# A change to a kernel

A Trainium2 kernel in Tile for eight cores. Each change is traced through the code before it is run; then its result is given, and at the end why.

## The inputs

From the reference program:

~~~python
kernel_name = 'mk_adj_preln_d2_adj_128_656e69'
~~~

The reference program's inputs, by name, type and shape, before any split over the cores:

~~~text
x: bfloat16 [16, 1024, 128]
adj: bfloat16 [16, 1024, 1024]
nodemask: bfloat16 [16, 1024]
L0_gnn_weight: bfloat16 [4, 128, 128]
L0_gnn_w_ih: bfloat16 [4, 384, 128]
L0_gnn_w_hh: bfloat16 [4, 384, 128]
L0_gnn_b_ih: bfloat16 [4, 384]
L0_gnn_b_hh: bfloat16 [4, 384]
L1_gnn_W: bfloat16 [4, 128, 128]
L1_gnn_b: bfloat16 [4, 128]
L1_gnn_gamma: bfloat16 [4, 128]
L1_gnn_beta: bfloat16 [4, 128]
~~~

## The kernel

This version passes the check below.

~~~python
from concourse import mybir
from concourse.libnrt import (
    PhysicalAddress,
    get_dma_mask_from_physical,
    logical_to_physical_core_id,
)
BF = mybir.dt.bfloat16
F32 = mybir.dt.float32
ACT = mybir.ActivationFunctionType
ALU = mybir.AluOpType
EPS = 1e-5
NTOT = 16384.0
def input_shard_spec():
    c = ("core_a", "core_b", "hbm")
    return {"x": (c, None, None), "adj": (c, None, None), "nodemask": (c, None)}
def kernel(tc, ins, outs):
    nc = tc.nc
    out = outs[0]
    x, adj, nodemask = ins["x"], ins["adj"], ins["nodemask"]
    v, s_, pe, gp, sp = nc.vector, nc.scalar, nc.tensor, nc.gpsimd, nc.sync
    with (
        tc.sbuf_pool(name="const", bufs=1) as cp,
        tc.sbuf_pool(name="work", bufs=2) as wp,
        tc.sbuf_pool(name="state", bufs=4) as hp,
        tc.tile_pool(name="dram", bufs=1, space=mybir_dram()) as dp,
        tc.psum_pool(name="psA", bufs=2) as psA,
        tc.psum_pool(name="psG", bufs=1) as psG,
        tc.psum_pool(name="psT", bufs=2) as psT,
    ):
        E = mybir.EngineType
        xs = [cp.tile([128, 8, 128], BF, name=f"x{b}") for b in range(2)]
        xr = [cp.tile([128, 8, 128], BF, name=f"xr{b}") for b in range(2)]
        A = [cp.tile([128, 8, 1024], BF, name=f"A{b}") for b in range(2)]
        AT = [cp.tile([128, 8, 1024], BF, name=f"AT{b}") for b in range(2)]
        wn = [cp.tile([128, 3, 128], BF, name=f"wn{j}") for j in range(2)]
        w0n = cp.tile([128, 128], BF, name="w0n")
        rows = cp.tile([36, 128], BF, name="rows")
        wT = {nm: cp.tile([128, 4, 384], BF, name=f"{nm}T") for nm in ("w_ih", "w_hh")}
        W0T = cp.tile([128, 4, 128], BF, name="W0T")
        W1 = cp.tile([128, 4, 128], BF, name="W1")
        bbc = cp.tile([128, 384], BF, name="bbc")
        maskb = cp.tile([128, 2, 1024], BF, name="maskb")
        def load_x(b):
            for h in range(2):
                sp.dma_start(
                    out=xs[b][:, h * 4 : h * 4 + 4, :],
                    in_=x[b, h * 512 : (h + 1) * 512, :].rearrange("(k p) c -> p k c", p=128),
                )
        def load_A(b, hf, k):
            sp.dma_start(
                out=A[b][:, k : k + 4, hf * 512 : (hf + 1) * 512],
                in_=adj[b, k * 128 : (k + 4) * 128, hf * 512 : (hf + 1) * 512].rearrange("(k p) n -> p k n", p=128),
            )
        def load_AT(i):
            sp.dma_start(out=AT[i // 8][:, i % 8, :],
                         in_=adj[i // 8, :, (i % 8) * 128 : (i % 8 + 1) * 128], transpose=True)
        with tc.manual_schedule(engines={E.SP}):
            load_x(0)
            load_A(0, 0, 0)
            sp.dma_start(out=wn[0][:], in_=ins["L0_gnn_w_ih"][0].rearrange("(g p) d -> p g d", p=128))
            sp.dma_start(out=w0n[:], in_=ins["L0_gnn_weight"][0])
            sp.dma_start(out=wn[1][:], in_=ins["L0_gnn_w_hh"][0].rearrange("(g p) d -> p g d", p=128))
            load_A(0, 0, 4)
            load_x(1)
            load_A(0, 1, 0)
            load_A(0, 1, 4)
            for hf in range(2):
                for k in (0, 4):
                    load_A(1, hf, k)
        ident = cp.tile([128, 128], BF, name="ident")
        identf = cp.tile([128, 128], F32, name="identf")
        ones = cp.tile([128, 128], F32, name="ones")
        gp.memset(ones[:], 1.0)
        gp.affine_select(out=identf[:], in_=ones[:], compare_op=ALU.is_equal, fill=0.0, base=0,
                         pattern=[[-1, 128]], channel_multiplier=1)
        gp.dma_start(out=rows[0:12, :], in_=ins["L0_gnn_b_ih"][:, :].rearrange("l (g p) -> (l g) p", p=128))
        gp.dma_start(out=rows[12:24, :], in_=ins["L0_gnn_b_hh"][:, :].rearrange("l (g p) -> (l g) p", p=128))
        gp.dma_start(out=rows[24:28, :], in_=ins["L1_gnn_gamma"][:, :])
        gp.dma_start(out=rows[28:32, :], in_=ins["L1_gnn_beta"][:, :])
        gp.dma_start(out=rows[32:36, :], in_=ins["L1_gnn_b"][:, :])
        mhalf = cp.tile([128, 4], F32, name="mhalf")
        gp.memset(mhalf[:], -0.5)
        epsT = cp.tile([128, 1], F32, name="epsT")
        v.memset(epsT[:], EPS)
        dummy = cp.tile([128, 1], F32, name="dummy")
        dummy2 = cp.tile([128, 1], F32, name="dummy2")
        al = [cp.tile([128, 8, 12 if i == 3 else 8], F32, name=f"al{i}") for i in range(4)]
        gp.memset(al[3][:], 0.0)
        hNt = [[cp.tile([128, 8, 132], BF, name=f"hN{b}{j}") for j in range(2)] for b in range(2)]
        for b in range(2):
            for j in range(2):
                gp.memset(hNt[b][j][:, :, 128:129], 1.0)
        def gq(q):
            return A[q // 2][:].rearrange("p k n -> p (k n)")[:, (q % 2) * 3584 : (q % 2 + 1) * 3584].rearrange(
                "p (r e) -> p r e", r=7
            )
        class LN:
            def __init__(self, src, dst4, use_sqrt, ndve, late=False):
                self.late = late
                self.src, self.dst, self.use_sqrt, self.nact = src, dst4, use_sqrt, 4 - ndve
                self.mv = wp.tile([128, 4, 2], F32, name="lnmv")
                self.rs = wp.tile([128, 4], F32, name="lnrs")
                self.nm = wp.tile([128, 4], F32, name="lnnm")
            def stats(self):
                st = wp.tile([128, 4, 6], F32, name="lnst")
                for k in range(4):
                    v.bn_stats(out=st[:, k, :], in_=self.src(k))
                for k in range(4):
                    v.bn_aggr(out=self.mv[:, k, :], in_=st[:, k, :])
                if not self.late:
                    self.stats2()
            def stats2(self):
                if self.use_sqrt:
                    self.sd = wp.tile([128, 4], F32, name="lnsd")
                    s_.activation(self.sd[:], self.mv[:, :, 1], ACT.Sqrt, bias=epsT[:])
                else:
                    v.tensor_scalar(self.rs[:], self.mv[:, :, 1], EPS, None, ALU.add)
                    gp.tensor_tensor(self.rs[:], self.rs[:], mhalf[:], ALU.pow)
            def scale(self):
                if self.use_sqrt:
                    v.reciprocal(self.rs[:], self.sd[:])
                v.scalar_tensor_tensor(out=self.nm[:], in0=self.mv[:, :, 0], scalar=-1.0, in1=self.rs[:],
                                       op0=ALU.mult, op1=ALU.mult)
            def apply(self):
                rs, nm, na = self.rs, self.nm, self.nact
                for k in range(na):
                    s_.activation(self.dst[:, k, :], self.src(k), ACT.Relu, bias=nm[:, k : k + 1], scale=rs[:, k : k + 1])
                for k in range(na, 4):
                    v.tensor_scalar(self.dst[:, k, :], self.src(k), rs[:, k : k + 1], nm[:, k : k + 1], ALU.mult, ALU.add)
                if na < 4:
                    v.tensor_scalar(self.dst[:, na:, :], self.dst[:, na:, :], 0.0, None, ALU.max)
        def a_mm(p, lhs, rhs, hf, ks):
            for k in ks:
                pe.matmul(p[:], lhs[:, k, 0:128], rhs[:, k, hf * 512 : (hf + 1) * 512], start=(k == 0), stop=(k == 7))
        hT = [None, None]
        hNd = [None, None]
        cols = cp.tile([128, 36], F32, name="cols")
        brz = cp.tile([128, 12], F32, name="brz")
        nb = cp.tile([128, 384], BF, name="nb")
        weff = cp.tile([128, 4, 384], BF, name="weff")
        hz = [cp.tile([128, 1024], BF, name=f"hz{b}") for b in range(2)]
        nz = [cp.tile([128, 1024], BF, name=f"nz{b}") for b in range(2)]
        hmT = [cp.tile([128, 1024], BF, name=f"hmT{b}") for b in range(2)]
        hN = [hNt[0][0], hNt[1][0]]
        degc = cp.tile([128, 16], F32, name="degc")
        degb = cp.tile([128, 2048], F32, name="degb")
        def make_weff(l):
            p = psT.tile([128, 512], F32, name="pt")
            pe.matmul(p[:, 0:384], W0T[:, l, :], wT["w_ih"][:, l, :], start=True, stop=True)
            s_.copy(weff[:, l, :], p[:, 0:384])
        def input_ln(b, ndve):
            hNd[b] = hp.tile([128, 8, 128], BF, name=f"hNd{b}", bufs=2)
            return [LN(lambda k, h=h: xs[b][:, h * 4 + k, :], hNd[b][:, h * 4 : h * 4 + 4, :], b == 0, ndve[h])
                    for h in range(2)]
        def input_T(b, h, evac):
            if b == 0:
                p = psT.tile([128, 512], F32, name="pt")
            else:
                p = psG.tile([128, 512], F32, name=("px", "ph")[h])
            for kk in range(4):
                pe.matmul(p[:, kk * 128 : (kk + 1) * 128], hNd[b][:, h * 4 + kk, :], ident[:], start=True, stop=True)
            evac(hT[b][:, h * 512 : (h + 1) * 512], p[:])
        def weights0(j):
            nm = ("w_ih", "w_hh")[j]
            p = psG.tile([128, 512], F32, name=("pr", "pz")[j])
            for g in range(3):
                pe.matmul(p[:, g * 128 : (g + 1) * 128], wn[j][:, g, :], ident[:], start=True, stop=True)
            if j == 0:
                pe.matmul(p[:, 384:512], w0n[:], ident[:], start=True, stop=True)
                s_.copy(W0T[:, 0, :], p[:, 384:512])
            (s_.copy if j == 0 else v.tensor_copy)(wT[nm][:, 0, :], p[:, 0:384])
        def biases():
            if True:
                pc = psT.tile([128, 512], F32, name="pt")
                pe.matmul(pc[:, 0:36], rows[:], ident[0:36, 0:36], start=True, stop=True)
                s_.copy(cols[:], pc[:, 0:36])
                v.tensor_add(brz[:], cols[:, 0:12], cols[:, 12:24])
        class Gate:
            def __init__(self, b, l, hf, mT, hnew, hNnew):
                self.b, self.l, self.hf, self.mT, self.hnew, self.hNnew = b, l, hf, mT, hnew, hNnew
                self.sl = slice(hf * 512, (hf + 1) * 512)
                self.h = hT[b]
            def mm(self):
                wi, wh = weff[:, self.l, :], wT["w_hh"][:, self.l, :]
                h, sl, mT = self.h, self.sl, self.mT
                self.pr = psG.tile([128, 512], F32, name="pr")
                self.pz = psG.tile([128, 512], F32, name="pz")
                if self.hf == 1 and self.b == 1 and self.l == 3:
                    self.px = psA.tile([128, 512], F32, name="pa")
                    self.ph = psA.tile([128, 512], F32, name="pa")
                elif self.hf == 0:
                    self.px = psG.tile([128, 512], F32, name="px")
                    self.ph = psG.tile([128, 512], F32, name="ph")
                else:
                    self.px = psT.tile([128, 512], F32, name="pt")
                    self.ph = psT.tile([128, 512], F32, name="pt")
                pe.matmul(self.pr[:], wh[:, 0:128], h[:, sl], start=True, stop=False)
                pe.matmul(self.pr[:], wi[:, 0:128], mT[:], start=False, stop=True)
                pe.matmul(self.ph[:], wh[:, 256:384], h[:, sl], start=True, stop=True)
                pe.matmul(self.px[:], wi[:, 256:384], mT[:], start=True, stop=True)
                pe.matmul(self.pz[:], wh[:, 128:256], h[:, sl], start=True, stop=False)
                pe.matmul(self.pz[:], wi[:, 128:256], mT[:], start=False, stop=True)
            def r(self):
                l = self.l
                self.rt = wp.tile([128, 512], BF, name="r")
                s_.activation(self.rt[:], self.pr[:], ACT.Sigmoid, bias=brz[:, l * 3 : l * 3 + 1])
            def t(self):
                l = self.l
                self.tt = wp.tile([128, 512], F32, name="t")
                v.scalar_tensor_tensor(out=self.tt[:], in0=self.ph[:], scalar=cols[:, 12 + l * 3 + 2 : 12 + l * 3 + 3],
                                       in1=self.rt[:], op0=ALU.add, op1=ALU.mult)
                v.tensor_add(self.tt[:], self.tt[:], self.px[:])
            def z(self):
                l = self.l
                self.zt = wp.tile([128, 512], BF, name="z")
                s_.activation(self.zt[:], self.pz[:], ACT.Sigmoid, bias=brz[:, l * 3 + 1 : l * 3 + 2])
            def n(self):
                l = self.l
                self.nt = wp.tile([128, 512], BF, name="n")
                s_.activation(self.nt[:], self.tt[:], ACT.Tanh, bias=cols[:, l * 3 + 2 : l * 3 + 3])
            def blend(self):
                b, sl, n, hf = self.b, self.sl, self.nt, self.hf
                d = wp.tile([128, 512], BF, name="d")
                v.tensor_sub(d[:], self.h[:, sl], n[:])
                v.tensor_mul(d[:], self.zt[:], d[:])
                v.tensor_add(self.hnew[:, sl], n[:], d[:])
                sp.dma_start(out=self.hNnew[:, hf * 4 : hf * 4 + 4, :], in_=self.hnew[:, sl], transpose=True)
            def pre(self, e=v):
                b, sl = self.b, self.sl
                zm = wp.tile([128, 512], BF, name="zm")
                self.c = wp.tile([128, 512], BF, name="cm")
                e.tensor_tensor(zm[:], self.zt[:], maskb[:, b, sl], ALU.mult)
                e.tensor_tensor(hz[b][:, sl], self.h[:, sl], zm[:], ALU.mult)
                e.tensor_tensor(self.c[:], maskb[:, b, sl], zm[:], ALU.subtract)
            def post(self):
                v.tensor_mul(nz[self.b][:, self.sl], self.nt[:], self.c[:])
        def bnd_T(b, hf):
            p = psT.tile([128, 512], F32, name="pt")
            pe.matmul(p[:], ident[:], xs[b][:, hf * 4 : hf * 4 + 4, :].rearrange("p k c -> p (k c)"), start=True, stop=False)
            for src in (hz, nz):
                for kk in range(4):
                    k = hf * 4 + kk
                    pe.matmul(p[:, kk * 128 : (kk + 1) * 128], src[b][:, k * 128 : (k + 1) * 128], ident[:],
                              start=False, stop=(src is nz and kk == 3))
            return LN(lambda k: p[:, k * 128 : (k + 1) * 128], hN[b][:, hf * 4 : hf * 4 + 4, 0:128], b == 1,
                      4 if b == 0 and hf == 1 else 0, b == 1)
        def rowsum(i, on_act):
            b, k = i // 8, i % 8
            if on_act:
                junk = wp.tile([128, 1024], BF, name="junka")
                s_.activation(junk[:], A[b][:, k, :], ACT.Copy, scale=-1.0, accum_out=degc[:, i : i + 1])
            else:
                junk = wp.tile([128, 1024], BF, name="junk")
                v.tensor_scalar(junk[:], A[b][:, k, :], -1.0, 0.0, ALU.mult, ALU.add, accum_out=degc[:, i : i + 1])
        def deg_finish():
            pd = psT.tile([128, 512], F32, name="pt")
            pe.matmul(pd[0:16, 0:128], degc[:], identf[:], start=True, stop=True)
            degr = cp.tile([16, 128], F32, name="degr")
            v.tensor_copy(degr[:], pd[0:16, 0:128])
            degd = dp.tile([16, 128], F32, name="degd")
            sp.dma_start(out=degd[:], in_=degr[:])
            sp.dma_start(out=degb[:], in_=degd[:].flatten().partition_broadcast(128))
        def evac_m(hf, p):
            m = wp.tile([128, 512], BF, name=f"mT{hf}")
            s_.copy(m[:], p[:])
            return m
        def step(b, l, nsum, nAT, hooks={}, pas=None):
            hook = lambda nm: hooks[nm]() if nm in hooks else None
            if pas is not None:
                m0 = evac_m(0, pas[0])
                a_mm(pas[1], hNd[b], A[b], 1, range(8))
            else:
                pas = [psA.tile([128, 512], F32, name="pa") for _ in range(2)]
                a_mm(pas[0], hNd[b], A[b], 0, range(8))
                m0 = evac_m(0, pas[0])
                if nsum > 0:
                    rowsum(cnt[0], True)
                    cnt[0] += 1
                a_mm(pas[1], hNd[b], A[b], 1, range(4))
                if b == 0:
                    make_weff(l)
                hook("m")
                hook("a")
                a_mm(pas[1], hNd[b], A[b], 1, range(4, 7))
                hook("a2")
                a_mm(pas[1], hNd[b], A[b], 1, [7])
            hnew = hNnew = None
            if l < 3:
                hnew = hp.tile([128, 1024], BF, name=f"hT{b}", bufs=2)
                hNnew = hp.tile([128, 8, 128], BF, name=f"hNd{b}", bufs=2)
            g0 = Gate(b, l, 0, m0, hnew, hNnew)
            g0.mm()
            m1 = evac_m(1, pas[1])
            hook("g0")
            g1 = Gate(b, l, 1, m1, hnew, hNnew)
            g0.r()
            g0.z()
            hook("t0")
            g0.t()
            if l == 3:
                g1.mm()
                if b == 0:
                    g0.pre()
                g1.r()
                hook("z0")
                if b == 1:
                    g0.pre(gp)
                g1.t()
                g0.n()
                hook("n0")
                g1.z()
                g0.post()
                g1.n()
                g1.pre()
                g1.post()
                for j in range(nsum - 1):
                    rowsum(cnt[0], False)
                    cnt[0] += 1
                return
            g1.mm()
            g1.r()
            hook("t1")
            g1.t()
            g0.n()
            g1.z()
            hook("n0")
            g0.blend()
            g1.n()
            hook("n1")
            g1.blend()
            for j in range(nsum - 1 if l > 0 else nsum):
                rowsum(cnt[0], False)
                cnt[0] += 1
            for _ in range(nAT):
                load_AT(cnt[1])
                cnt[1] += 1
            if l < 3:
                hT[b] = hnew
                hNd[b] = hNnew
        cnt = [0, 0]
        with tc.manual_schedule(engines={E.PE, E.Activation, E.DVE, E.SP, E.Pool}):
            wz = cp.tile([128, 512], BF, name="wz")
            v.memset(wz[:], 0.0)
            pw = psG.tile([128, 512], F32, name="ph")
            for _ in range(12):
                pe.matmul(pw[:], wz[:, 0:128], wz[:], start=True, stop=True)
            v.tensor_copy(ident[:], identf[:])
            pas = [psA.tile([128, 512], F32, name="pa") for _ in range(2)]
            lns = input_ln(0, (2, 4))
            hT[0] = hp.tile([128, 1024], BF, name="hT0", bufs=2)
            lns[0].stats()
            lns[0].scale()
            lns[0].apply()
            a_mm(pas[0], hNd[0], A[0], 0, range(4))
            lns[1].stats()
            input_T(0, 0, s_.copy)
            weights0(0)
            s_.activation(dummy[:], W0T[:, 0, 0:1], ACT.Sigmoid, scale=0.0)
            lns[1].scale()
            lns[1].apply()
            weights0(1)
            make_weff(0)
            a_mm(pas[0], hNd[0], A[0], 0, range(4, 8))
            m0 = evac_m(0, pas[0])
            lns = input_ln(1, (2, 2))
            lns[0].stats()
            input_T(0, 1, v.tensor_copy)
            biases()
            hnew = hp.tile([128, 1024], BF, name="hT0", bufs=2)
            hNnew = hp.tile([128, 8, 128], BF, name="hNd0", bufs=2)
            g0 = Gate(0, 0, 0, m0, hnew, hNnew)
            g0.mm()
            lns[1].stats()
            g0.r()
            g0.z()
            lns[0].scale()
            lns[0].apply()
            g0.t()
            a_mm(pas[1], hNd[0], A[0], 1, range(8))
            m1 = evac_m(1, pas[1])
            pas = [psA.tile([128, 512], F32, name="pa") for _ in range(2)]
            a_mm(pas[0], hNd[1], A[1], 0, range(4))
            g0.n()
            lns[1].scale()
            lns[1].apply()
            g1 = Gate(0, 0, 1, m1, hnew, hNnew)
            g1.mm()
            g1.r()
            g0.blend()
            sp.dma_start(out=W0T[:, 1:4, :].rearrange("d l c -> d (l c)"),
                         in_=ins["L0_gnn_weight"][1:4].rearrange("l c d -> (l c) d"), transpose=True)
            for j, nm in enumerate(("w_ih", "w_hh")):
                sp.dma_start(out=wT[nm][:, 1:4, :].rearrange("d l g -> d (l g)"),
                             in_=ins["L0_gnn_" + nm][1:4].rearrange("l g d -> (l g) d"), transpose=True)
                if j == 0:
                    g1.t()
                    g1.z()
                    g1.n()
                    hT[1] = hp.tile([128, 1024], BF, name="hT1", bufs=2)
                    for h in range(2):
                        input_T(1, h, v.tensor_copy)
                    a_mm(pas[0], hNd[1], A[1], 0, range(4, 8))
                    g1.blend()
            hT[0], hNd[0] = hnew, hNnew
            for b in range(2):
                sp.dma_start(out=xr[b][:].rearrange("p (h k) c -> p h k c", h=2), in_=x[b].rearrange("(h p k) c -> p h k c", h=2, k=4))
            for b in range(2):
                sp.dma_start(out=maskb[:, b, :], in_=nodemask[b, :].partition_broadcast(128))
            sp.dma_start(out=W1[:], in_=ins["L1_gnn_W"][:, :, :].rearrange("l c d -> c l d"))
            sp.dma_start(out=bbc[:], in_=ins["L1_gnn_b"][0:3, :].flatten().partition_broadcast(128))
            step(1, 0, 3, 3, pas=pas)
            v.tensor_scalar(nb[:], bbc[:], -1.0, None, ALU.mult)
            step(0, 1, 3, 3)
            step(1, 1, 3, 3)
            step(0, 2, 3, 3)
            step(1, 2, 3, 4)
            step(0, 3, 1, 0)
            bl = [None, None]
            def b0():
                bl[0] = bnd_T(0, 0)
                bl[0].stats()
            def b01():
                bl[1] = bnd_T(0, 1)
            def b1():
                bl[1].stats()
            def b2():
                bl[0].scale()
                bl[1].scale()
                bl[0].apply()
            def b3():
                bl[1].apply()
            step(1, 3, 0, 0, {"m": deg_finish, "a": b0, "a2": b01, "t0": b1, "z0": b2, "n0": b3})
            gp.tensor_copy(dummy2[:], al[3][:, 0, 0:1])
        with tc.collective(replica_groups=[list(range(8))], shared_outs=[t[:] for t in al] + [A[0][:], A[1][:]], sems=20) as cc:
            def hm_final(b, h):
                sl = slice(h * 512, (h + 1) * 512)
                v.scalar_tensor_tensor(out=hmT[b][:, sl], in0=hz[b][:, sl], scalar=cols[:, 31:32], in1=nz[b][:, sl],
                                       op0=ALU.add, op1=ALU.add)
            def exchange(i, st, mid=None):
                inc = cc.remote_dma_broadcast_einops(al[i][:], st[:], remote_sem=cc.sems[i], repeat="R p f -> S p R f")
                cc.wait_inc(cc.sems[i], inc, acquire=[al[i][:]])
                if mid is not None:
                    mid()
                mm = wp.tile([128, 2], F32, name="mm")
                v.tensor_reduce(mm[:], al[i][:].rearrange("p r (f q) -> p f r q", f=2), mybir.AxisListType.XY, ALU.add)
                var = wp.tile([128, 1], F32, name="var")
                v.scalar_tensor_tensor(out=var[:], in0=mm[:, 0:1], scalar=mm[:, 0:1], in1=mm[:, 1:2],
                                       op0=ALU.mult, op1=ALU.subtract)
                v.tensor_scalar(var[:], var[:], -1.0 / (NTOT * NTOT), 0.0, ALU.mult, ALU.max)
                sd = wp.tile([128, 1], F32, name="sd")
                s_.activation(sd[:], var[:], ACT.Sqrt, bias=epsT[:])
                mean = wp.tile([128, 1], F32, name="mean")
                v.tensor_scalar(mean[:], mm[:, 0:1], 1.0 / NTOT, None, ALU.mult)
                s = wp.tile([128, 1], F32, name="sS")
                v.reciprocal(s[:], sd[:])
                v.tensor_mul(s[:], s[:], cols[:, 24 + i : 25 + i])
                if i == 3:
                    return s, mean
                nt = wp.tile([128, 1], F32, name="nT")
                v.scalar_tensor_tensor(out=nt[:], in0=mean[:], scalar=s[:], in1=cols[:, 28 + i : 29 + i],
                                       op0=ALU.mult, op1=ALU.subtract)
                return s, nt
            def finish_uT(b, hf, p, st):
                u = wp.tile([128, 512], BF, name=f"u{b}{hf}")
                if st is None:
                    (s_.copy if b == 0 or hf == 0 else v.tensor_copy)(u[:], p[:])
                else:
                    s, tps = st
                    tp = tps[b * 2 + hf]
                    v.scalar_tensor_tensor(out=u[:], in0=p[:], scalar=s[:], in1=tp[:], op0=ALU.mult, op1=ALU.add)
                return u
            def gram(b, pg):
                for k in range(8):
                    pe.matmul(pg[:, 0:129], hN[b][:, k, 0:128], hN[b][:, k, 0:129],
                              start=(b == 0 and k == 0), stop=(b == 1 and k == 7))
            def emit_W(b, i, us, mid=None):
                dst = hNt[b][(i + 1) % 2]
                for hf in range(2):
                    if hf == 1 and mid is not None:
                        mid()
                    if b == 0 and i == 0:
                        p = psG.tile([128, 512], F32, name=("pr", "pz")[hf])
                    else:
                        p = psT.tile([128, 512], F32, name="pt")
                    for kk in range(4):
                        pe.matmul(p[:, kk * 128 : (kk + 1) * 128], us[hf][:, kk * 128 : (kk + 1) * 128], W1[:, i, :],
                                  start=True, stop=True)
                    v.tensor_tensor(
                        out=dst[:, hf * 4 : hf * 4 + 4, 0:128],
                        in0=p[:].rearrange("p (k c) -> p k c", k=4),
                        in1=nb[:, i * 128 : (i + 1) * 128].unsqueeze(1).to_broadcast([128, 4, 128]),
                        op=ALU.max,
                    )
                hN[b] = dst
            st3 = cp.tile([128, 12], F32, name="st3")
            h3 = [cp.tile([128, 1024], BF, name=f"h3{b}") for b in range(2)]
            def emit_W3(j, b, c0, n, u):
                hs = h3[b][:, c0 : c0 + n]
                p = psT.tile([128, 512], F32, name="pt") if j % 2 == 0 else psA.tile([128, 512], F32, name="pa")
                pe.matmul(p[:, 0:n], W1[:, 3, :], u, start=True, stop=True)
                s_.activation(hs, p[:, 0:n], ACT.Relu, bias=cols[:, 35:36], accum_out=st3[:, j : j + 1])
                return j, hs, n
            def square3(a, on_act=False):
                j, hs, n = a
                if on_act:
                    sj = wp.tile([128, 512], BF, name="sja")
                    s_.activation(sj[:, 0:n], hs, ACT.Square, scale=NTOT**0.5, accum_out=st3[:, 6 + j : 7 + j])
                    return
                sj = wp.tile([128, 512], BF, name="sj")
                v.scalar_tensor_tensor(out=sj[:, 0:n], in0=hs, scalar=NTOT, in1=hs, op0=ALU.mult, op1=ALU.mult,
                                       accum_out=st3[:, 6 + j : 7 + j])
            with tc.manual_schedule(engines={E.PE, E.DVE, E.Activation}):
                us = {}
                for i in range(4):
                    sT = None
                    if i == 0:
                        p00 = psG.tile([128, 512], F32, name="px")
                        p01 = psG.tile([128, 512], F32, name="ph")
                        p10 = psA.tile([128, 512], F32, name="pa")
                        p11 = psA.tile([128, 512], F32, name="pa")
                    else:
                        p00 = psA.tile([128, 512], F32, name="pa")
                        p01 = psA.tile([128, 512], F32, name="pa")
                        p10 = psG.tile([128, 512], F32, name="pr")
                        p11 = psG.tile([128, 512], F32, name="pz") if i < 3 else None
                    if i == 0:
                        for k in range(5):
                            a_mm(p00, hN[0], AT[0], 0, [k])
                            a_mm(p01, hN[0], AT[0], 1, [k])
                        s_.activation(dummy[:], hN[0][:, 7, 0:1], ACT.Sqrt, scale=0.0, bias=1.0)
                        q0 = bnd_T(1, 0)
                        q0.stats()
                        a_mm(p00, hN[0], AT[0], 0, range(5, 8))
                        a_mm(p01, hN[0], AT[0], 1, range(5, 8))
                        q1 = bnd_T(1, 1)
                        us[0, 0] = finish_uT(0, 0, p00, None)
                        us[0, 1] = finish_uT(0, 1, p01, None)
                        q0.stats2()
                        q0.scale()
                        q0.apply()
                        q1.stats()
                        q1.stats2()
                        q1.scale()
                        q1.apply()
                        emit_W(0, 0, [us[0, 0], us[0, 1]])
                        for k in range(4):
                            a_mm(p10, hN[1], AT[1], 0, [k])
                            a_mm(p11, hN[1], AT[1], 1, [k])
                        a_mm(p10, hN[1], AT[1], 0, range(4, 8))
                        us[1, 0] = finish_uT(1, 0, p10, None)
                        a_mm(p11, hN[1], AT[1], 1, range(4, 8))
                        us[1, 1] = finish_uT(1, 1, p11, None)
                        continue
                    if i > 0:
                        pg = psG.tile([128, 512], F32, name="ph")
                        gram(0, pg)
                        emit_W(1, i - 1, [us[1, 0], us[1, 1]], lambda: a_mm(p00, hN[0], AT[0], 0, [0]))
                        if i < 3:
                            hm_final(i - 1, 0)
                        a_mm(p00, hN[0], AT[0], 0, range(1, 4))
                        gram(1, pg)
                        st = wp.tile([128, 8], F32, name="st")
                        v.memset(st[:], 0.0)
                        gj = wp.tile([128, 128], F32, name="gj")
                        v.tensor_copy(st[:, 0:1], pg[:, 128:129])
                        v.scalar_tensor_tensor(out=gj[:], in0=pg[:, 0:128], scalar=NTOT, in1=identf[:], op0=ALU.mult,
                                               op1=ALU.mult, accum_out=st[:, 4:5])
                        s, nt = exchange(i - 1, st, (lambda: hm_final(i - 1, 1)) if i < 3 else None)
                        tps = []
                        for q in range(4):
                            tp = wp.tile([128, 512], F32, name="Tp", bufs=4)
                            s_.activation(tp[:], degb[:, q * 512 : (q + 1) * 512], ACT.Copy, scale=nt[:])
                            tps.append(tp)
                        sT = (s, tps)
                        a_mm(p00, hN[0], AT[0], 0, range(4, 8))
                    a_mm(p01, hN[0], AT[0], 1, range(8))
                    us[0, 0] = finish_uT(0, 0, p00, sT)
                    us[0, 1] = finish_uT(0, 1, p01, sT)
                    a_mm(p10, hN[1], AT[1], 0, range(8))
                    if i < 3:
                        us[1, 0] = finish_uT(1, 0, p10, sT)
                    else:
                        u10 = wp.tile([128, 512], BF, name="u10")
                        ut = wp.tile([128, 512], F32, name="ut", bufs=1)
                        s_.activation(ut[:], p10[:], ACT.Copy, scale=s[:])
                        gp.tensor_tensor(u10[:], ut[:], tps[2][:], ALU.add)
                        us[1, 0] = u10
                    if i < 3:
                        a_mm(p11, hN[1], AT[1], 1, range(4))
                        emit_W(0, i, [us[0, 0], us[0, 1]])
                        a_mm(p11, hN[1], AT[1], 1, range(4, 8))
                        us[1, 1] = finish_uT(1, 1, p11, sT)
                        continue
                    u11 = wp.tile([128, 512], BF, name="u11")
                    w = [emit_W3(0, 0, 0, 512, us[0, 0][:]), emit_W3(1, 0, 512, 512, us[0, 1][:])]
                    square3(w[0])
                    pieces = ((0, 256), (256, 384), (384, 512))
                    for j, (c0, c1) in enumerate(pieces):
                        p = psG.tile([128, 512], F32, name=("px", "pz", "pr")[j])
                        for k in range(8):
                            pe.matmul(p[:, 0 : c1 - c0], hN[1][:, k, 0:128], AT[1][:, k, 512 + c0 : 512 + c1],
                                      start=(k == 0), stop=(k == 7))
                        v.scalar_tensor_tensor(out=u11[:, c0:c1], in0=p[:, 0 : c1 - c0], scalar=s[:],
                                               in1=tps[3][:, c0:c1], op0=ALU.mult, op1=ALU.add)
                        if j == 0:
                            square3(w[1], True)
                        if j == 1:
                            w.append(emit_W3(2, 1, 0, 512, us[1, 0][:]))
                    w.append(emit_W3(3, 1, 512, 256, u11[:, 0:256]))
                    square3(w[2])
                    for j in (1, 2):
                        c0, c1 = pieces[j]
                        w.append(emit_W3(3 + j, 1, 512 + c0, c1 - c0, u11[:, c0:c1]))
                    for a in w[3:]:
                        square3(a)
                po = []
                for q, tag in enumerate(("px", "ph", "pr", "pz")):
                    p = psG.tile([128, 512], F32, name=tag)
                    pe.matmul(p[:], ident[:], xr[q // 2][:, (q % 2) * 4 : (q % 2) * 4 + 4, :].rearrange("p k c -> p (k c)"),
                              start=True, stop=False)
                    for kk in range(4):
                        pe.matmul(p[:, kk * 128 : (kk + 1) * 128],
                                  hmT[q // 2][:, (q % 2) * 512 : (q % 2 + 1) * 512].rearrange("c (p k) -> c k p", k=4)[:, kk, :], ident[:],
                                  start=False, stop=False)
                    po.append(p)
                s, mean = exchange(3, st3)
                ys = []
                affs = []
                for q in range(4):
                    aff = wp.tile([128, 512], BF, name="aff", bufs=4)
                    v.tensor_scalar(aff[:], h3[q // 2][:, (q % 2) * 512 : (q % 2 + 1) * 512], mean[:], s[:], ALU.subtract, ALU.mult)
                    affs.append(aff)
                for q in range(4):
                    for kk in range(4):
                        k = (q % 2) * 4 + kk
                        pe.matmul(po[q][:, kk * 128 : (kk + 1) * 128],
                                  affs[q][:].rearrange("c (p k) -> c k p", k=4)[:, kk, :], ident[:],
                                  start=False, stop=(kk == 3))
                    y = cp.tile([128, 512], BF, name=f"y{q}")
                    if q % 2 == 0:
                        s_.copy(y[:], po[q][:])
                    else:
                        v.tensor_copy(y[:], po[q][:])
                    ys.append(y)
            outr = out.rearrange("(r b) (h p k) c -> b h p r k c", b=2, h=2, k=4)
            chunks = [(q, h * 64, h * 64 + 64) for q in range(4) for h in range(2)]
            def store(e, q, p0, p1, r0, r1, src):
                e.dma_start(out=outr[q // 2, q % 2][p0:p1, r0:r1],
                             in_=src.rearrange("p r (k c) -> p r k c", k=4))
            for arm in tc.SwitchCoreId([E.Pool, E.SP, E.Activation]):
                me = arm.logical % 8
                if me == 0:
                    cc.wait_entry_barrier(synchronizes=[A[0][:], A[1][:]])
                    def own(q):
                        store(sp if q < 2 else s_, q, 0, 128, 0, 1, ys[q][:].rearrange("p (r e) -> p r e", r=1))
                    def near(j):
                        q, p0, p1 = chunks[j]
                        cc.wait_inc(cc.sems[4 + j], 48, acquire=[gq(q)[p0:p1, 0:3, :]])
                        store(sp, q, p0, p1, 1, 4, gq(q)[p0:p1, 0:3, :])
                    def far(j):
                        q, p0, p1 = chunks[j]
                        cc.wait_inc(cc.sems[12 + j], 32, acquire=[gq(q)[p0:p1, 3:7, :]])
                        store(s_, q, p0, p1, 4, 8, gq(q)[p0:p1, 3:7, :])
                    for q in range(4):
                        own(q)
                    for j in range(8):
                        near(j)
                        far(j)
                    continue
                tgt = logical_to_physical_core_id(arm.logical - me, arm.node_id_4, trn_type="TRN2")
                pa_ = PhysicalAddress.from_phys(tgt, node_id=arm.node_id_4)
                mask = get_dma_mask_from_physical(arm.pa.phys, tgt)
                for j, (q, p0, p1) in enumerate(chunks):
                    cc.remote_dma(gq(q)[p0:p1, me - 1, :], ys[q][p0:p1, :], remote_sem=cc.sems[(4 if me < 4 else 12) + j],
                                  pid=pa_.pnc, routing_id=pa_.rid, dma_engine_mask=mask)
def mybir_dram():
    import concourse.bass as bass
    return bass.MemoryType.DRAM
~~~

## The check

Each version is built for the chip and then run in the instruction-level simulator with its race detector on. The run must end, and the outputs must be finite and agree with the reference within bounds. A version can fail by a data race, a semaphore race, a deadlock, NaN or inf, wrong values, a read of memory that it has not written, or a refusal by the build. The simulator fills memory that was never written with NaN and refuses most reads of bytes that still belong to an earlier tile. Tile gives a tile its slot at its first write; tiles of one tag take their slots in the order in which the code first writes them, while other ready work may be reordered; a deadlock over slots is found when the kernel is built.

## Change 1, to the kernel above

~~~diff
--- before.py
+++ after.py
@@ -40,16 +40,17 @@
         W1 = cp.tile([128, 4, 128], BF, name="W1")
         bbc = cp.tile([128, 384], BF, name="bbc")
         maskb = cp.tile([128, 2, 1024], BF, name="maskb")
+        maskp = cp.tile([128, 2, 1024], BF, name="maskp")
         def load_x(b):
             for h in range(2):
                 sp.dma_start(
                     out=xs[b][:, h * 4 : h * 4 + 4, :],
-                    in_=x[b, h * 512 : (h + 1) * 512, :].rearrange("(k p) c -> p k c", p=128),
+                    in_=x[b, h * 512 : (h + 1) * 512, :].rearrange("(p k) c -> p k c", k=4),
                 )
         def load_A(b, hf, k):
             sp.dma_start(
                 out=A[b][:, k : k + 4, hf * 512 : (hf + 1) * 512],
-                in_=adj[b, k * 128 : (k + 4) * 128, hf * 512 : (hf + 1) * 512].rearrange("(k p) n -> p k n", p=128),
+                in_=adj[b, k * 128 : (k + 4) * 128, hf * 512 : (hf + 1) * 512].rearrange("(p k) n -> p k n", k=4),
             )
         def load_AT(i):
             sp.dma_start(out=AT[i // 8][:, i % 8, :],
@@ -57,12 +58,12 @@
         with tc.manual_schedule(engines={E.SP}):
             load_x(0)
             load_A(0, 0, 0)
-            sp.dma_start(out=wn[0][:], in_=ins["L0_gnn_w_ih"][0].rearrange("(g p) d -> p g d", p=128))
+            sp.dma_start(out=wn[0][:], in_=ins["L0_gnn_w_ih"][0].rearrange("(p g) d -> p g d", g=3))
             sp.dma_start(out=w0n[:], in_=ins["L0_gnn_weight"][0])
-            sp.dma_start(out=wn[1][:], in_=ins["L0_gnn_w_hh"][0].rearrange("(g p) d -> p g d", p=128))
+            sp.dma_start(out=wn[1][:], in_=ins["L0_gnn_w_hh"][0].rearrange("(p g) d -> p g d", g=3))
+            load_A(0, 1, 0)
             load_A(0, 0, 4)
             load_x(1)
-            load_A(0, 1, 0)
             load_A(0, 1, 4)
             for hf in range(2):
                 for k in (0, 4):
@@ -99,14 +100,18 @@
                 self.late = late
                 self.src, self.dst, self.use_sqrt, self.nact = src, dst4, use_sqrt, 4 - ndve
                 self.mv = wp.tile([128, 4, 2], F32, name="lnmv")
+                self.st = wp.tile([128, 4, 6], F32, name="lnst")
                 self.rs = wp.tile([128, 4], F32, name="lnrs")
                 self.nm = wp.tile([128, 4], F32, name="lnnm")
+            def bn(self, ks):
+                for k in ks:
+                    v.bn_stats(out=self.st[:, k, :], in_=self.src(k))
             def stats(self):
-                st = wp.tile([128, 4, 6], F32, name="lnst")
+                self.bn(range(4))
+                self.aggr()
+            def aggr(self):
                 for k in range(4):
-                    v.bn_stats(out=st[:, k, :], in_=self.src(k))
-                for k in range(4):
-                    v.bn_aggr(out=self.mv[:, k, :], in_=st[:, k, :])
+                    v.bn_aggr(out=self.mv[:, k, :], in_=self.st[:, k, :])
                 if not self.late:
                     self.stats2()
             def stats2(self):
@@ -168,7 +173,8 @@
             if j == 0:
                 pe.matmul(p[:, 384:512], w0n[:], ident[:], start=True, stop=True)
                 s_.copy(W0T[:, 0, :], p[:, 384:512])
-            (s_.copy if j == 0 else v.tensor_copy)(wT[nm][:, 0, :], p[:, 0:384])
+            (s_.copy if j == 0 else v.tensor_copy)(wT[nm][:, 0, :].rearrange("d (p g) -> d g p", g=3),
+                                                   p[:, 0:384].rearrange("d (g p) -> d g p", g=3))
         def biases():
             if True:
                 pc = psT.tile([128, 512], F32, name="pt")
@@ -229,18 +235,18 @@
                 b, sl = self.b, self.sl
                 zm = wp.tile([128, 512], BF, name="zm")
                 self.c = wp.tile([128, 512], BF, name="cm")
-                e.tensor_tensor(zm[:], self.zt[:], maskb[:, b, sl], ALU.mult)
+                e.tensor_tensor(zm[:], self.zt[:], maskp[:, b, sl], ALU.mult)
                 e.tensor_tensor(hz[b][:, sl], self.h[:, sl], zm[:], ALU.mult)
-                e.tensor_tensor(self.c[:], maskb[:, b, sl], zm[:], ALU.subtract)
+                e.tensor_tensor(self.c[:], maskp[:, b, sl], zm[:], ALU.subtract)
             def post(self):
                 v.tensor_mul(nz[self.b][:, self.sl], self.nt[:], self.c[:])
         def bnd_T(b, hf):
             p = psT.tile([128, 512], F32, name="pt")
-            pe.matmul(p[:], ident[:], xs[b][:, hf * 4 : hf * 4 + 4, :].rearrange("p k c -> p (k c)"), start=True, stop=False)
+            pe.matmul(p[:], ident[:], xr[b][:, hf * 4 : hf * 4 + 4, :].rearrange("p k c -> p (k c)"), start=True, stop=False)
             for src in (hz, nz):
                 for kk in range(4):
-                    k = hf * 4 + kk
-                    pe.matmul(p[:, kk * 128 : (kk + 1) * 128], src[b][:, k * 128 : (k + 1) * 128], ident[:],
+                    blk = src[b][:, hf * 512 : (hf + 1) * 512].rearrange("c (k i p) -> c i p k", k=4, i=4)[:, kk]
+                    pe.matmul(p[:, kk * 128 : (kk + 1) * 128], blk, ident[:],
                               start=False, stop=(src is nz and kk == 3))
             return LN(lambda k: p[:, k * 128 : (k + 1) * 128], hN[b][:, hf * 4 : hf * 4 + 4, 0:128], b == 1,
                       4 if b == 0 and hf == 1 else 0, b == 1)
@@ -253,16 +259,12 @@
                 junk = wp.tile([128, 1024], BF, name="junk")
                 v.tensor_scalar(junk[:], A[b][:, k, :], -1.0, 0.0, ALU.mult, ALU.add, accum_out=degc[:, i : i + 1])
         def deg_finish():
-            pd = psT.tile([128, 512], F32, name="pt")
-            pe.matmul(pd[0:16, 0:128], degc[:], identf[:], start=True, stop=True)
-            degr = cp.tile([16, 128], F32, name="degr")
-            v.tensor_copy(degr[:], pd[0:16, 0:128])
-            degd = dp.tile([16, 128], F32, name="degd")
-            sp.dma_start(out=degd[:], in_=degr[:])
-            sp.dma_start(out=degb[:], in_=degd[:].flatten().partition_broadcast(128))
+            degd = dp.tile([2048], F32, name="degd")
+            sp.dma_start(out=degd[:].rearrange("(g p k) -> p g k", g=4, k=4), in_=degc[:].rearrange("p (g k) -> p g k", k=4))
+            sp.dma_start(out=degb[:], in_=degd[:].partition_broadcast(128))
         def evac_m(hf, p):
             m = wp.tile([128, 512], BF, name=f"mT{hf}")
-            s_.copy(m[:], p[:])
+            s_.copy(m[:].rearrange("c (k p) -> c k p", k=4), p[:].rearrange("c (p k) -> c k p", k=4))
             return m
         def step(b, l, nsum, nAT, hooks={}, pas=None):
             hook = lambda nm: hooks[nm]() if nm in hooks else None
@@ -349,16 +351,19 @@
             lns = input_ln(0, (2, 4))
             hT[0] = hp.tile([128, 1024], BF, name="hT0", bufs=2)
             lns[0].stats()
+            lns[1].bn([0, 1])
             lns[0].scale()
             lns[0].apply()
             a_mm(pas[0], hNd[0], A[0], 0, range(4))
-            lns[1].stats()
+            lns[1].bn([2, 3])
+            lns[1].aggr()
+            weights0(0)
             input_T(0, 0, s_.copy)
-            weights0(0)
             s_.activation(dummy[:], W0T[:, 0, 0:1], ACT.Sigmoid, scale=0.0)
+            weights0(1)
             lns[1].scale()
             lns[1].apply()
-            weights0(1)
+            a_mm(pas[1], hNd[0], A[0], 1, range(4))
             make_weff(0)
             a_mm(pas[0], hNd[0], A[0], 0, range(4, 8))
             m0 = evac_m(0, pas[0])
@@ -376,7 +381,7 @@
             lns[0].scale()
             lns[0].apply()
             g0.t()
-            a_mm(pas[1], hNd[0], A[0], 1, range(8))
+            a_mm(pas[1], hNd[0], A[0], 1, range(4, 8))
             m1 = evac_m(1, pas[1])
             pas = [psA.tile([128, 512], F32, name="pa") for _ in range(2)]
             a_mm(pas[0], hNd[1], A[1], 0, range(4))
@@ -403,9 +408,12 @@
                     g1.blend()
             hT[0], hNd[0] = hnew, hNnew
             for b in range(2):
-                sp.dma_start(out=xr[b][:].rearrange("p (h k) c -> p h k c", h=2), in_=x[b].rearrange("(h p k) c -> p h k c", h=2, k=4))
+                sp.dma_start(out=xr[b][:].rearrange("p (h k) c -> p h k c", h=2), in_=x[b].rearrange("(h k p) c -> p h k c", h=2, k=4))
             for b in range(2):
                 sp.dma_start(out=maskb[:, b, :], in_=nodemask[b, :].partition_broadcast(128))
+            for b in range(2):
+                gp.tensor_copy(maskp[:, b, :].rearrange("c (h k p) -> c h k p", h=2, k=4),
+                               maskb[:, b, :].rearrange("c (h p k) -> c h k p", h=2, k=4))
             sp.dma_start(out=W1[:], in_=ins["L1_gnn_W"][:, :, :].rearrange("l c d -> c l d"))
             sp.dma_start(out=bbc[:], in_=ins["L1_gnn_b"][0:3, :].flatten().partition_broadcast(128))
             step(1, 0, 3, 3, pas=pas)
@@ -616,11 +624,11 @@
                 po = []
                 for q, tag in enumerate(("px", "ph", "pr", "pz")):
                     p = psG.tile([128, 512], F32, name=tag)
-                    pe.matmul(p[:], ident[:], xr[q // 2][:, (q % 2) * 4 : (q % 2) * 4 + 4, :].rearrange("p k c -> p (k c)"),
+                    pe.matmul(p[:], ident[:], xs[q // 2][:, (q % 2) * 4 : (q % 2) * 4 + 4, :].rearrange("p k c -> p (k c)"),
                               start=True, stop=False)
                     for kk in range(4):
                         pe.matmul(p[:, kk * 128 : (kk + 1) * 128],
-                                  hmT[q // 2][:, (q % 2) * 512 : (q % 2 + 1) * 512].rearrange("c (p k) -> c k p", k=4)[:, kk, :], ident[:],
+                                  hmT[q // 2][:, (q % 2) * 512 + kk * 128 : (q % 2) * 512 + (kk + 1) * 128], ident[:],
                                   start=False, stop=False)
                     po.append(p)
                 s, mean = exchange(3, st3)
~~~

### Trace

1. The hunks, in order.
 - `maskp`: new const tile, [128, 2, 1024] BF, 4096 B per partition.
 - `load_x`, `load_A`: rows change from `(k p)` to `(p k)`, k=4, per 512 block.
 - `wn[0]`, `wn[1]`: rows become `(p g)`. `load_A(0, 1, 0)` moves forward on SP.
 - `LN`: `lnst` is created in `__init__`; `stats` splits into `bn` and `aggr`.
 - `weights0`: the PSUM to `wT` copy permutes.
 - `Gate.pre`: reads `maskp`.
 - `bnd_T`: adds `xr`, and `blk` is a two-free-dim stationary operand.
 - `deg_finish`: loses its `pt` bank, its matmul and `degr`; `degd` becomes [2048].
 - `evac_m`: permutes columns.
 - Prologue: `bn`, `weights0` and the `pas[1]` matmuls are reordered.
 - `xr` load becomes `(h k p)`; Pool copies `maskb` to `maskp`.
 - `po`: uses `xs` and contiguous `hmT` blocks.

2. Is the first contraction still paired? `xs[b][p, h*4+k]` is node h*512+4p+k, and `hNd` keeps that slot. `load_A` with k=0 or 4 covers rows 0..511 or 512..1023, and `A[b][p, k]` holds row 4p+k of the block. For slot 5, partition 7, both give 512+28+1 = 541. Each matmul sums over p for one k, so the pairs match. Output columns are natural nodes.

3. Does `mT` align with `hT`? `input_T` writes column kk*128+p from node 4p+kk. `evac_m` writes `m[c, k*128+p]` from `p[c, 4p+k]`. Position 130 (k=1, p=2) takes column 9 on both sides. The transposing DMA in `blend` sends position k*128+p to partition p, slot k, which is again node 4p+k, matching `A` in the next step. Closed for every layer, since the gates are elementwise per column or mix only channels.

4. Weights. `wn[j][p, g]` is row 3p+g; the transposes give PSUM column g*128+p for that row; the copy goes to `(p g)` index 3p+g. With g=2, p=127 it is row 383. `make_weff` and the gate slices see natural columns, and the 384:512 columns for `W0T` are untouched. Both PSUM views are reads; the outputs are SBUF bf16.

5. Mask. `maskp[c, b, h*512+k*128+p] = maskb[c, b, h*512+4p+k]`, the gate order. Both operands are SBUF, legal for Pool, with three free dims. Who writes before `pre`? The Pool copies are emitted before `step(1, 0, ...)`, while `pre` runs only at l=3, on DVE and Pool, and Tile supplies the waits. Could Pool stalling on the `maskb` DMA close a cycle? The SP queue ahead of that DMA holds `g0.blend` and `g1.blend` transposes, weight transposes and `xr`. Those need layer 0 gates on PE, ACT and DVE, and the `pow` of `input_ln(1)`, which stands earlier on Pool. No later Pool instruction is needed. The copies are same-partition, so the Q7 core caution does not reach them.

6. `bnd_T` must return natural order, because `AT[b][p, k, n]` is adj[n, k*128+p]. `xr[p, h*4+k]` is now node h*512+k*128+p. For `blk`, position k*128+i*32+p is node 4(32i+p)+k = 128i+4p+k. Picking i=kk and flattening (p, k) gives node 128*kk+j, j=4p+k. For kk=3, j=127: p=31, k=3, position 384+96+31 = 511, node 511. Correct. The start matmul covers all 512 columns of the bank first, then sixteen accumulate, counting both `src` tiles with four blocks each twice over the two calls. Corrected: eight accumulate per call, one per `src` and kk.

7. Is `blk` a legal stationary operand? Its shape is [128, 32, 4] with steps 1 and 128: dim 0 steps one row, and the later dims stay inside the partition row (largest offset 1023). The Trainium skill's page "SBUF — State Buffer" gives an operand as a start plus step/count pairs of a 4-D layout, and partitions from dim 0 alone; this fits. It carries 128 columns against a [128, 128] output slice. Whether the builder insists on a flat `lhsT` is not in the printed lines; this remains a residual risk.

8. Degrees. `degc[p, b*8+k]` belongs to node b*1024+(k//4)*512+4p+k%4. The store writes `degc[p, g*4+k]` at g*512+4p+k: column 13 (g=3, k=1), p=5 goes to 1557, which is 1024+512+21. Columns written: 3, 3, 3, 3, 3 and 1 over the steps, 16 in all, before the `"m"` hook. The broadcast reads `degd` through the same DRAM tile, so its wait on the store is Tile's. `degb` is natural, as is `p` in `finish_uT`. The 1-D DRAM tile is new; no printed rule for DRAM tiles forbids it.

9. Removing `pd` takes one `pt` allocation away. In `step(1,3)`, `bnd_T(0,0)` and `bnd_T(0,1)` take the two `pt` slots, g1 uses `psA`, g0 uses `psG`. The next `pt` is `bnd_T(1, 0)`, after both `apply` calls are emitted. No slot cycle.

10. Output. `xs` is never rewritten, so `po` starts from node 4p+k. `hmT` comes from `hz` and `nz` in permuted order, so block kk column p is node 4p+kk. `h3` is natural and `affs` still uses `(p k)`, giving 4p+kk. All three agree with `outr`'s `(h p k)`.

11. Prologue order. PE: pas[0] k 0..3, weights0(0), input_T(0,0), weights0(1), pas[1] k 0..3, make_weff, pas[0] k 4..7. Does early pas[1] read unwritten slots? It reads `hNd[0]` slots 0..3 only, written by `lns[0].apply()`, and `A[0]` half 1 slots 0..3 from `load_A(0, 1, 0)`. It starts at k=0 in its own `psA` bank and later resumes with `range(4, 8)`, without a second start. Nothing else takes a `pa` slot between: the next pair follows `m1`. ACT: `weights0(0)` copies, then the `input_T` copy, in PE's order. DVE: the `weights0(1)` copy precedes `lns[1].scale`, while PE needs `lns[1].apply` only at pas[0] k=4. No cycle.

12. `lnst`, bufs=2: first writes are L0a, L0b, L1a, L1b, then bl0, bl1, q0, q1. Each earlier tile's last read is its `aggr`, emitted before the tile two later is written. `bn([0, 1])` and `bn([2, 3])` fill all four entries before `aggr`.

13. Space, with tiles rounded to 32 B. Const: 92928 through `maskp`; identities, ones, small tiles, `al`, `hNt` bring 103936; `cols`, `brz`, `nb`, `weff` 108000; `hz`, `nz`, `hmT` 120288; `degc`, `degb` 128544; `wz`, `st3`, `h3`, `y` 137824. State: 16384. Work: 2 × 21440 = 42880, plus `Tp` 8192, `ut` 2048, `aff` 4096. Total 211424. The SBUF page gives about 208 KiB (about 212,800 bytes), leaving about 1,400 B. It fits, though narrowly; an unseen reservation above that would refuse it.

14. The forecast is a pass. Permutations cancel at every junction, slots and queues stay acyclic, and each moved read has a writer. The riskiest new access is `blk` in `bnd_T`, closed by `"c (k i p) -> c i p k"` yielding node 128*kk+4p+k. Remaining doubt lies in the multi-dim `lhsT`, the 1-D DRAM tile and the margin of about 1,400 B, all build questions.

Verdict before the run: it passes the check (chance of passing: 79 in 100).

### Result

The version was refused by the build.

~~~text
AssertionError: matmul: the stationary operand (lhsT) lowers to [[1024, 128], [1, 32], [128, 4]], which must be a [K, M] pattern with exactly one free dimension (got 3 dims including the partition dim); slice or rearrange lhsT so its free dims merge (the compiler back end: "RHS AP can only have one free dimension")
~~~

## Trying a fix

The message says that `lhsT` must have one free dimension but lowers to [[1024, 128], [1, 32], [128, 4]]. This is `blk` in `bnd_T`: rows of 1024 elements on 128 partitions, then p with step 1 and count 32, then k with step 128 and count 4. These two dims cannot merge, since a step of 128 is not 1/4 of 1. The change's `blk` line set it off by gathering node 128*kk+4p+k at matmul time. A repair must supply natural blocks through a single-step operand. `pre` and `post` can scatter position k*128+p to 4p+k while writing `hz` and `nz`, at no extra instruction. `bnd_T` then reads 128 adjacent columns. `hmT` becomes natural too, so `po` must select nodes 4p+kk with a step of 4, which is one free dimension.

~~~diff
--- before.py
+++ after.py
@@ -237,8 +237,12 @@
                 self.c = wp.tile([128, 512], BF, name="cm")
                 e.tensor_tensor(zm[:], self.zt[:], maskp[:, b, sl], ALU.mult)
-                e.tensor_tensor(hz[b][:, sl], self.h[:, sl], zm[:], ALU.mult)
+                e.tensor_tensor(hz[b][:, sl].rearrange("c (p k) -> c k p", k=4),
+                                self.h[:, sl].rearrange("c (k p) -> c k p", k=4),
+                                zm[:].rearrange("c (k p) -> c k p", k=4), ALU.mult)
                 e.tensor_tensor(self.c[:], maskp[:, b, sl], zm[:], ALU.subtract)
             def post(self):
-                v.tensor_mul(nz[self.b][:, self.sl], self.nt[:], self.c[:])
+                v.tensor_mul(nz[self.b][:, self.sl].rearrange("c (p k) -> c k p", k=4),
+                             self.nt[:].rearrange("c (k p) -> c k p", k=4),
+                             self.c[:].rearrange("c (k p) -> c k p", k=4))
         def bnd_T(b, hf):
             p = psT.tile([128, 512], F32, name="pt")
@@ -246,5 +250,5 @@
             for src in (hz, nz):
                 for kk in range(4):
-                    blk = src[b][:, hf * 512 : (hf + 1) * 512].rearrange("c (k i p) -> c i p k", k=4, i=4)[:, kk]
+                    blk = src[b][:, (hf * 4 + kk) * 128 : (hf * 4 + kk + 1) * 128]
                     pe.matmul(p[:, kk * 128 : (kk + 1) * 128], blk, ident[:],
                               start=False, stop=(src is nz and kk == 3))
@@ -629,5 +633,5 @@
                     for kk in range(4):
                         pe.matmul(p[:, kk * 128 : (kk + 1) * 128],
-                                  hmT[q // 2][:, (q % 2) * 512 + kk * 128 : (q % 2) * 512 + (kk + 1) * 128], ident[:],
+                                  hmT[q // 2][:, (q % 2) * 512 : (q % 2 + 1) * 512].rearrange("c (p k) -> c k p", k=4)[:, kk, :], ident[:],
                                   start=False, stop=False)
                     po.append(p)
~~~

Both stationary operands now have one free dimension, with step 1 in `bnd_T` and step 4 in `po`, the latter as in the passing kernel. `hz`, `nz` and `hmT` agree in natural order, and the natural `xr` and permuted `xs` still match their consumers. No tile, instruction or queue position is added. The new risk is the scattered `hz` write, on Pool for one gate; it stays within its partition. The tight 211424-byte total and later scheduling remain unproved by the stopped build. Chance of passing: 84 in 100.

The patched version passed the check.

The pass confirms that the build accepts both one-free-dimension operands and that values, races, slots and the space total hold together. The patched version was not run on a chip. The patch cures the fault for the check and adds no ordering. It gives up the contiguous `hmT` blocks of `po` and the contiguous writes of `hz` and `nz`. The four edits ran together, so none is proven alone. The printed code shows no other stationary operand to mend.

## Why change 1 failed

The deciding rule comes from the message, a refusal by the build: a stationary operand is a [K, M] pattern whose free dimensions merge into one. Legal partition steps and a correct element order do not meet it. Before the change, `bnd_T` sliced 128 adjacent columns of `hz` and `nz`, which were in natural order. The gather in `po` stepped by 4 with kk fixed, which is also one free dimension.

On a chip. The build refuses this version, so no program exists and nothing reaches a chip.

The trace in hindsight. Step 7 went wrong. It derived "[128, 32, 4] with steps 1 and 128" correctly, then took it as legal from the SBUF page's general 4-D operand layout, assuming that this layout settles the stationary operand too. The printed code gave a hint, not proof: every other stationary operand, including the strided `hmT` and `affs` views, reduces to one free dimension, while multi-dim views occur on copies and DMAs. Step 7 named the residual risk and step 14 repeated it, yet the forecast stayed a pass.

Step 10's contiguous `hmT` blocks were right for the permuted order of `hz` and `nz`; the patched version makes that order natural, so `po` needs its stepped view again.

Step 13 recounts the same: 88832 bytes before `maskp`, 92928 with it, 211424 in all and about 1,400 B left. The patched version adds no tile, and its pass also settles for the check the two other build doubts of step 14, the 1-D DRAM tile and the margin. The permutation algebra in steps 2 to 6 was consistent, with step 6's count of sixteen corrected in its own text.

To carry over. When a change passes a rearranged view as the `lhsT` of a matmul, write out its step and count pairs and check that the free dims merge into one; the general operand layout does not settle legality there.
